# A change to a kernel

A Trainium2 kernel in raw Bass. Each change is traced through the code before it is run; then its result is given, and at the end why.

## The inputs

From the reference program:

~~~python
kernel_name = 'mk_seq_preln_d2_jaxref_r8_48e5ea'
~~~

The reference program's inputs, by name, type and shape:

~~~text
L0_attn_x: float32 [2, 1024, 256]
L0_attn_ln_q_g: float32 [256]
L0_attn_ln_q_b: float32 [256]
L0_attn_Wq: float32 [256, 256]
L0_attn_bq: float32 [256]
L0_attn_ln_kv_g: float32 [256]
L0_attn_ln_kv_b: float32 [256]
L0_attn_Wkv: float32 [256, 512]
L0_attn_bkv: float32 [512]
L0_attn_ln_h_g: float32 [16]
L0_attn_ln_h_b: float32 [16]
L0_attn_Wo: float32 [256, 256]
L0_attn_bo: float32 [256]
L0_ffn_w_router: float32 [64, 256]
L0_ffn_wg: float32 [64, 256, 176]
L0_ffn_wv: float32 [64, 256, 176]
L0_ffn_wo: float32 [64, 176, 256]
L0_ffn_swg: float32 [256, 176]
L0_ffn_swv: float32 [256, 176]
L0_ffn_swo: float32 [176, 256]
L1_attn_w_q_a: float32 [256, 192]
L1_attn_q_a_ln_w: float32 [192]
L1_attn_w_q_b: float32 [192, 3072]
L1_attn_w_kv_a: float32 [256, 128]
L1_attn_kv_a_ln_w: float32 [64]
L1_attn_w_kv_b: float32 [64, 4096]
L1_attn_w_o: float32 [2048, 256]
L1_ffn_W1: float32 [1024, 256]
L1_ffn_W2: float32 [256, 1024]
L1_ffn_W3: float32 [1024, 256]
~~~

## The kernel

This version passes the check below. Parts that the changes do not touch are left out, as marked.

~~~python
from contextlib import ExitStack
import numpy as np
import concourse.bass as bass
from concourse import mybir
ALU = mybir.AluOpType
ACT = mybir.ActivationFunctionType
AX = mybir.AxisListType
F32 = mybir.dt.float32
BF16 = mybir.dt.bfloat16
F32R = mybir.dt.float32r
U32 = mybir.dt.uint32
P = 128
B, S, D = 2, 1024, 256
T = B * S // P
TB = S // P
# ... lines 16 to 27 left out
def tables():
# ... lines 29 to 40 left out
    rope = np.stack([np.concatenate([c, c], 1), np.concatenate([-s, s], 1)], axis=1)
    rope = rope.reshape(TB, P, 2, 64).transpose(1, 0, 2, 3)
# ... lines 43 to 49 left out
class Mem:
    def __init__(self, nc, ctx, suffix=""):
        self.nc, self.ctx, self.suffix, self.sems = nc, ctx, suffix, []
    def sb(self, name, shape, dt=F32):
        return self.ctx.enter_context(self.nc.sbuf_tensor(name + self.suffix, shape, dt))
    def ps(self, name, shape, dt=F32):
        return self.ctx.enter_context(self.nc.psum_tensor(name + self.suffix, shape, dt))
    def sem(self, name):
        self.sems.append(self.nc.alloc_semaphore(name))
        return self.sems[-1]
    def free_semaphores(self):
        self.nc.clear_and_free_semaphores(self.sems)
        self.nc.all_engine_barrier()
def sems(m, prefix, names):
    return {n: m.sem(f"{prefix}_{n}") for n in names.split()}
def layernorm_stats(nc, m, name, x, mean_var, rstd, t0=0, t1=T):
    with ExitStack() as ctx, nc.Block() as block:
        layernorm_stats_in(block, Mem(nc, ctx), m, name, x, mean_var, rstd, t0, t1)
def layernorm_stats_in(block, l, m, name, x, mean_var, rstd, t0=0, t1=T, loaded=None, again=None,
                       taken=None):
# ... lines 70 to 74 left out
    def _(dve):
# ... lines 76 to 80 left out
        for t in range(t0, t1):
            if taken is None:
                dve.wait_ge(d["stats_done"], t - t0 + 1)
            else:
                dve.wait_ge(taken[1], t1 - t0)
            dve.bn_aggr(mean_var[:, t, :], stats[:, t, :]).then_inc(d["aggr_done"], 1)
        dve.wait_ge(d["aggr_done"], t1 - t0)
# ... lines 88 to 90 left out
        dve.reciprocal(rstd[:, t0:t1], std[:, 0, t0:t1]).then_inc(d["rstd_done"], 1)
        if again is not None:
            dve.wait_ge(d["rstd_done"], 1)
            dve.tensor_tensor(again[:, :], var, rstd[:, :], ALU.mult).then_inc(d["half_done"], 1)
            dve.wait_ge(d["half_done"], 1)
            dve.tensor_tensor(again[:, :], again[:, :], rstd[:, :], ALU.mult).then_inc(d["var_done"], 1)
# ... lines 97 to 109 left out
def three_passes(pe, out, terms):
    n = 0
    for a_head, a_rest, b_head, b_rest in terms:
        for a, b in ((a_head, b_head), (a_head, b_rest), (a_rest, b_head)):
            i = pe.matmul(out, a, b, start=n == 0, stop=n == 3 * len(terms) - 1)
            n += 1
    return i
def split_weights(block, m, name, weights):
    headed, resting = m.sem(f"{name}_headed"), m.sem(f"{name}_rest")
    @block.scalar
    def _(act):
        for whole, head, _ in weights:
            for k in range(whole.shape[1]):
                act.activation(head[:, k, :], whole[:, k, :], ACT.Copy).then_inc(headed, 1)
    def rests(eng, of):
        n = 0
        for i, (whole, head, rest) in enumerate(weights):
            for k in range(whole.shape[1]):
                n += 1
                if i == of:
                    eng.wait_ge(headed, n)
                    eng.tensor_tensor(rest[:, k, :], whole[:, k, :], head[:, k, :], ALU.subtract).then_inc(resting, 1)
# ... lines 132 to 242 left out
def l0_project(nc, m, c, x, mean_var, rstd, norm_var, slots, zero, cleared, w_qkv, bias_qkv, g_h, b_h, rot, qT, kT, v, duplicated):
    NH = 2 * H0
    with ExitStack() as ctx:
# ... lines 246 to 285 left out
        with nc.Block() as block:
# ... lines 287 to 292 left out
            def _(dve):
# ... lines 294 to 304 left out
                def normalise(t, u):
                    reuse(dve, xT_done, t, 1)
                    dve.tensor_scalar(xh[:, :], x[:, t, :], mean_var[:, t, 0:1], rstd[:, bass.ds(t, 1)],
                                      ALU.subtract, ALU.mult).then_inc(xh_done, 1)
# ... lines 309 to 336 left out
                def scale(t, u):
# ... lines 338 to 366 left out
            def _(pool):
                def parts(t, u):
                    q, k = stack[:, u, 0:H0, :], stack[:, u, H0:NH, :]
                    def slot(s, i):
# ... lines 371 to 374 left out
                    pool.tensor_tensor(rest[:, :, :], val[:, u], stack[:, u, :, 0:HD], ALU.subtract).then_inc(r1_done, 1)
                    pool.wait_ge(p2_done, t + 1)
                    pool.tensor_tensor(slot(q, 5), rest[:, 0:H0], slot(q, 4), ALU.subtract).then_inc(p3_done, 1)
                    pool.tensor_tensor(slot(k, 2), rest[:, H0:NH], slot(k, 4), ALU.subtract).then_inc(p3_done, 1)
# ... lines 379 to 387 left out
            def _(act):
# ... lines 389 to 392 left out
                def turned_x(t, u):
                    act.wait_ge(xT_done, t + 1)
                    reuse(act, qkv_done, t, 2)
                    act.activation(xhT[:, u, :, :], xT_ps[:, u, 0:DK * P].rearrange("p (k n) -> p k n", k=DK),
                                   ACT.Copy).then_inc(xhT_done, 1)
# ... lines 398 to 412 left out
                def first_part(t, u):
                    act.wait_ge(val_done, t + 1)
                    reuse(act, turned, t, 2, 4)
                    act.activation(stack[:, u, :, 0:HD], val[:, u], ACT.Copy).then_inc(p1_done, 1)
                def more_parts(t, u):
                    act.wait_ge(r1_done, t + 1)
                    act.activation(stack[:, u, :, 4 * HD:5 * HD], rest[:, :, :], ACT.Copy).then_inc(p2_done, 1)
                def evacuate(b, t, u, banks=range(4)):
                    for i in banks:
# ... lines 422 to 424 left out
                        act.activation(dst, turn_ps[0:ROWS0, i], ACT.Copy).then_inc(evacuated, 1)
# ... lines 426 to 504 left out
def l0_attend(nc, m, c, qT, kT, v, att, duplicated):
# ... lines 506 to 514 left out
    with ExitStack() as ctx:
# ... lines 516 to 554 left out
        with nc.Block() as block:
            @block.tensor
            def _(pe):
# ... lines 558 to 603 left out
                def step(g, previous, s, left):
                    rows = rows_of(s, left)
# ... lines 606 to 631 left out
            def _(dve):
# ... lines 633 to 635 left out
                def parts(g, qh):
# ... lines 637 to 645 left out
                    dve.scalar_tensor_tensor(row_rests, row_maxima, -1.0, by_tile[:, 0], ALU.mult,
                                             ALU.subtract).then_inc(r_done, 1)
# ... lines 648 to 650 left out
                    dve.tensor_tensor(by_tile[:, 2], row_rests, by_tile[:, 1], ALU.subtract).then_inc(parts_done, 1)
# ... lines 652 to 680 left out
            def _(act):
                def weight(g, s, j):
# ... lines 683 to 694 left out
                def copy_out(g, qh):
                    act.wait_ge(pv_done, g * 16 + (FREE_W + 8 * qh + 8))
                    act.wait_ge(oT_done, g * 2 + (FREE_T + qh - 1))
                    act.activation(outT[:, qh, :], o_ps[:, :], ACT.Copy).then_inc(o_copied, 1)
# ... lines 699 to 733 left out
def layer0_attention(nc, m, c, a, work, x_dram, loaded, slots, zero, cleared):
    with ExitStack() as ctx:
# ... lines 736 to 741 left out
        mean_var = l.sb("mean_var", [P, T, 2])
        rstd = l.sb("rstd", [P, T])
# ... lines 744 to 747 left out
        qT = l.sb("qT", [P, B, H0, S], BF16)
        kT = l.sb("kT", [P, B, H0, S], BF16)
# ... lines 750 to 755 left out
NE, TOPK, FE = 64, 6, 176
# ... lines 757 to 762 left out
ROWS = OVER0 + NOVER * P
# ... lines 764 to 793 left out
def load_over(eng, a, slots, over_table, i, rows, wgv, wo, sem):
    own = eng.value_load(over_table[0:1, bass.ds(i, 1)], min_val=0, max_val=NE - 1)
    region = slots[OVER0:ROWS, :].rearrange("(e p) d -> e p d", p=P)
    eng.dma_start(rows, region[bass.ds(i, 1)].rearrange("o p d -> (o p) d")).then_inc(sem, 16)
    load_expert(eng, wgv, wo, sem, *(a[f"L0_ffn_w{s}"][bass.ds(own, 1)].rearrange("o r n -> (o r) n") for s in "gvo"))
def moe_experts(nc, m, c, a, slots, wgv, wo, bufs, over_table, over_rows, over_first, over_loaded):
    NG4 = NE // QUAD
    with ExitStack() as ctx:
        l = Mem(nc, ctx)
        rows = l.sb("rows", [P, QUAD, 2, D])
# ... lines 804 to 832 left out
        with nc.Block() as block:
# ... lines 834 to 952 left out
            def _(act):
                def head_up(g, b):
# ... lines 955 to 958 left out
                    act.activation(gv_head[:, b % 2].rearrange("p k n -> p (k n)"),
                                   wgv[:, b % QUAD].rearrange("p k n -> p (k n)"), ACT.Copy).then_inc(d["gv_headed"], 1)
                def head_down(g, b):
# ... lines 962 to 965 left out
                    act.activation(o_head[:, b % QUAD], wo[:, b % QUAD], ACT.Copy).then_inc(d["o_headed"], 1)
                def head_hidden(g, b):
# ... lines 968 to 971 left out
                    act.activation(h_head[:, b], hid[:, b % 2], ACT.Copy).then_inc(d["h_headed"], 1)
                def copy_out(g, b):
# ... lines 974 to 979 left out
                    act.activation(out[:, b % 2], y_ps[:, :, :], ACT.Copy).then_inc(d["y_copied"], 1)
# ... lines 981 to 1002 left out
            def _(dve):
# ... lines 1004 to 1012 left out
                def quad(g):
                    for b in range(QUAD):
# ... lines 1015 to 1025 left out
                        dve.tensor_tensor(h_rest[:, b], hid[:, b % 2], h_head[:, b], ALU.subtract).then_inc(d["h_rested"], 1)
# ... lines 1027 to 1156 left out
H1, DN, DR, DV, R, QLR = 16, 128, 64, 128, 64, 192
QC = QLR // 2
KV = R + DR
RMS_EPS = 1e-6
SM1 = float(DN + DR) ** -0.5
HP = H1 // 2
def moe_stream(nc, m, c, a, att, x_dram, x, slot, weight, over_table, slots, cleared, w_a, w_q, w_o1, kv_gain, rope):
# ... lines 1164 to 1166 left out
    with ExitStack() as ctx:
# ... lines 1168 to 1172 left out
        w_o = l.sb("w_o", [P, DK, D])
        bias_o = l.sb("bias_o", [P, D])
        stats = l.sb("ln2_stats", [P, 2, 6])
        mean_var = l.sb("mean_var2", [P, T, 2])
        eps = l.sb("eps2", [P, 1])
        std = l.sb("std2", [P, T])
        rstd = l.sb("rstd2", [P, T])
# ... lines 1180 to 1218 left out
        at_ps = l.ps("at_ps", [P, 512])
# ... lines 1220 to 1238 left out
        with nc.Block() as block:
            @block.sync
            def _(sp):
                sp.dma_start(w_o[:, :, :], a["L0_attn_Wo"].rearrange("(k p) n -> p k n", p=P)).then_inc(d["o_loaded"], 16)
# ... lines 1243 to 1258 left out
                sp.dma_start(rope[:, :, :, :], a["rope_table"]).then_inc(d["w_loaded"], 16)
# ... lines 1260 to 1267 left out
            def _(pool):
# ... lines 1269 to 1286 left out
                pool.wait_ge(d["scattered"], 16 * T * TOPK)
            @block.tensor
            def _(pe):
                def output(t):
                    if t == 0:
                        pe.wait_ge(d["o_loaded"], 32)
                    pe.wait_ge(d["at_copied"], t + 1)
# ... lines 1294 to 1368 left out
                def shared_up(n):
                    if n == 0:
                        pe.wait_ge(d["s_loaded"], LOADS)
                        pe.wait_ge(d["padded"], 1)
                        pe.wait_ge(d["abs_read"], H1)
                        pe.wait_ge(d["out_read"], H1)
                    reuse(pe, d["hid_done"], n, 1)
                    expert_up(pe, wgv, xT[:, :, n * PAIR:(n + 1) * PAIR], up_ps).then_inc(d["up_done"], 1)
                def shared_down(n, i):
                    pe.wait_ge(d["hid_done"], n + 1)
                    reuse(pe, d["sy_added"], 2 * n + i, 2)
                    if i == 0:
                        pe.wait_ge(d["added"], min(n + CHUNKS_AT + 1, T))
                    else:
                        pe.wait_ge(d["at_copied"], T)
# ... lines 1384 to 1416 left out
            def _(act):
# ... lines 1418 to 1422 left out
                def copy_attended(t):
                    act.wait_ge(d["at_turned"], t + 1)
                    reuse(act, d["y_done"], t, 2)
                    act.activation(attT[:, t % 2], at_ps[:, 0:D].rearrange("p (k n) -> p k n", k=DK), ACT.Copy
                                   ).then_inc(d["at_copied"], 1)
                def copy_x(t):
                    act.wait_ge(d["x_turned"], t + 1)
                    act.activation(xT[:, :, t * P:(t + 1) * P], x_ps[:, 0:D].rearrange("p (k n) -> p k n", k=DK),
                                   ACT.Copy).then_inc(d["x_copied"], 1)
                def copy_logits(t):
                    act.wait_ge(d["log_done"], t + 1)
                    act.activation(logits[:, t, :], l_ps[:, 0:NE], ACT.Copy).then_inc(d["log_copied"], 1)
                def deviation(t):
                    if t == 0:
                        act.wait_ge(d["eps_made"], 1)
                    act.wait_ge(d["aggr_done"], t + 1)
                    act.activation(std[:, t:t + 1], mean_var[:, t, 1:2], ACT.Sqrt, bias=eps[:, 0:1]
                                   ).then_inc(d["std_done"], 1)
                def copy_head(h):
                    act.wait_ge(d["w_turned"], h + 1)
                    reuse(act, d["out_done"], h, 2)
                    act.activation(turned[:, h % 2, :], turn_w, ACT.Copy).then_inc(d["w_copied"], 1)
                def read_head(h):
                    u = h % 2
                    act.wait_ge(d["abs_done"], h + 1)
                    for k in range(2):
                        i = act.activation(w_q[0:QC, k, h, 0:R], abs_w[0:QC, k * R:(k + 1) * R], ACT.Copy,
                                           scale=q_gain[:, k:k + 1])
# ... lines 1451 to 1496 left out
            def _(dve):
                def add_attended(t):
# ... lines 1499 to 1501 left out
                    dve.tensor_tensor(x[:, t, :], x[:, t, :], y_ps[:, 0:D], ALU.add).then_inc(d["added"], 1)
                    dve.wait_ge(d["added"], t + 1)
                    dve.bn_stats(stats[:, t % 2, :], x[:, t, :]).then_inc(d["stats_done"], 1)
                    dve.wait_ge(d["stats_done"], t + 1)
                    dve.bn_aggr(mean_var[:, t, :], stats[:, t % 2, :]).then_inc(d["aggr_done"], 1)
                def normalise(t):
                    dve.wait_ge(d["std_done"], t + 1)
                    dve.reciprocal(rstd[:, t:t + 1], std[:, t:t + 1]).then_inc(d["rstd_done"], 1)
                    dve.wait_ge(d["rstd_done"], t + 1)
# ... lines 1511 to 1526 left out
                def put(t):
# ... lines 1528 to 1547 left out
                    dve.tensor_tensor(jump[:, 1], history[:, t], opened[:, :], ALU.subtract).then_inc(d["jump_done"], 1)
# ... lines 1549 to 1566 left out
                    dve.tensor_copy(slot[:, t, :], slot_f[:, :]).then_inc(d["slot_done"], 1)
# ... lines 1568 to 1576 left out
                def softmax():
                    dve.wait_ge(d["indf_done"], T)
                    dve.tensor_tensor(logits[:, :, :], logits[:, :, :], top[:, :, 0:1].to_broadcast([P, T, NE]), ALU.subtract
                                      ).then_inc(d["shift_done"], 1)
                    dve.tensor_tensor(top_exp[:, :, :], top[:, :, 0:TOPK], top[:, :, 0:1].to_broadcast([P, T, TOPK]),
                                      ALU.subtract).then_inc(d["tsh_done"], 1)
                def weights():
# ... lines 1584 to 1589 left out
                    dve.tensor_tensor(weight[:, :, :], top_exp[:, :, :], einv[:, :].unsqueeze(2).to_broadcast([P, T, TOPK]),
# ... lines 1591 to 1609 left out
                dve.tensor_tensor(upper[:, :], ones[:, :], lower[:, :], ALU.subtract).then_inc(d["upper_made"], 1)
# ... lines 1611 to 1625 left out
                    if 0 <= s - 1 < T:
                        normalise(s - 1)
                    if 0 <= n < T // 2:
                        hidden(n)
                    if n > 0:
                        add_shared(n - 1, 0)
                        add_shared(n - 1, 1)
                    if s == T + 4:
                        softmax()
                        owners()
                weights()
# ... lines 1637 to 1650 stand in the diff
        ms = l.sb("a_ms", [P, 2])
        std = l.sb("a_std", [P, 2])
        stats = l.sb("x_stats", [P, 2, 6])
        var_eps = l.sb("x_vareps", [P, TB])
        x_std = l.sb("x_std", [P, TB])
        inv = l.sb("a_inv", [P, 2])
# ... lines 1657 to 1663 stand in the diff
        ones = q[:, :, :].rearrange("p (t w h) n -> p t w h n", t=TB, w=2)[:, :, :, 0, 0:R]
        x_ps = l.ps("x1_ps", [P, 512])
        a_ps = l.ps("a1_ps", [P, 512])
        at_ps = l.ps("at1_ps", [P, 512])
        q_ps = l.ps("q1_ps", [P, 2, 512])
        t_ps = l.ps("qt1_ps", [P, 2, 512])
        q_v = [q_ps[:, i, :].rearrange("p (h n) -> p h n", h=4) for i in range(2)]
        def combined(n):
            return (n + 1) * TOPK
        def before(eng, used, t, per=1):
            if not isinstance(t, int) or t + n0 > 0:
                eng.wait_ge(used, (t + n0) * per)
        with nc.Block() as block:
            @block.tensor
            def _(pe):
                def turn_x(t):
                    pe.wait_ge(d["xh_done"], t + (n0 + 1))
# ... lines 1681 to 1684 left out
                def project_a(t):
                    pe.wait_ge(d["xhT_done"], t + (n0 + 1))
                    before(pe, d["sq_done"], t, 2)
                    before(pe, d["qa_done"], t)
                    before(pe, d["k_mul_done"], t, 4)
                    for k in range(DK):
                        i = pe.matmul(a_ps[:, 0:QLR + KV], xhT[:, k, :], w_a[:, k, :], start=k == 0, stop=k == DK - 1)
                    i.then_inc(d["a_done"], 1)
                def turn_a(t):
                    pe.wait_ge(d["qa_done"], t + (n0 + 1))
                    pe.wait_ge(d["kf_done"], (t + (n0 + 1)) * 2)
                    before(pe, d["at_copied"], t, 2)
                    for k in range(2):
                        pe.transpose(at_ps[0:QC, k * P:(k + 1) * P], qa[:, k * QC:(k + 1) * QC], c.ident[:, :])
# ... lines 1699 to 1712 stand in the diff
                        pe.wait_ge(d["q_rot"], (t + n0) * 4 + (i + 1))
                        pe.wait_ge(d["q_abs"], (t + n0) * 4 + (i + 1))
                        pe.wait_ge(d["qT_done"], (t + n0) * 4 + (FREE_T + i - 1))
                        for j in range(4):
                            x = pe.transpose(t_ps[:, i % 2, j * P:(j + 1) * P], q[:, 4 * i + j, :], c.ident[:, :])
                        x.then_inc(d["turned"], 1)
                if b == 0:
                    pe.sem_inc(d["turned"], FREE_Q)
                turn_x(0)
                project_a(0)
# ... lines 1723 to 1741 left out
            def _(dve):
                def normalise(t):
                    before(dve, d["xT_done"], t)
                    dve.tensor_scalar(xh[:, :], x[:, t + n0, :], mean_var[:, t + n0, 0:1], rstd[:, bass.ds(t + n0, 1)],
                                      ALU.subtract, ALU.mult).then_inc(d["xh_done"], 1)
                def latents(t):
                    n = t + (n0 + 1)
# ... lines 1749 to 1753 left out
                    k_pe = a_ps[:, QLR + R:QLR + KV]
                    half = DR // 2
                    before(dve, d["at_done"], t)
                    dve.tensor_tensor(kro[:, 0, :], k_pe, rope[:, t, 0, :], ALU.mult).then_inc(d["k_mul_done"], 1)
                    dve.tensor_tensor(kro[:, 1, 0:half], k_pe[:, half:DR], rope[:, t, 1, 0:half], ALU.mult
                                      ).then_inc(d["k_mul_done"], 1)
                    dve.tensor_tensor(kro[:, 1, half:DR], k_pe[:, 0:half], rope[:, t, 1, half:DR], ALU.mult
# ... lines 1761 to 1764 left out
                    dve.tensor_tensor(kf[:, R:KV], kro[:, 0, :], kro[:, 1, :], ALU.add).then_inc(d["kf_done"], 1)
# ... lines 1766 to 1771 left out
                    dve.tensor_tensor(kf[:, 0:R], kf[:, 0:R], kv_gain[:, :], ALU.mult).then_inc(d["kf_done"], 1)
                def rotate(t, combining=False):
                    half = DR // 2
                    for i in range(4):
                        n = (t + n0) * 4 + (i + 1)
                        v = q_v[i % 2]
                        own, oth = q_own[:, i % 2], q_oth[:, i % 2]
                        def table(w, lo, hi):
                            return rope[:, t, w, lo:hi].rearrange("p (o e) -> p o e", o=1).to_broadcast([P, 4, hi - lo])
                        dve.wait_ge(d["q_abs"], n)
                        dve.tensor_tensor(own, v[:, :, R:KV], table(0, 0, DR), ALU.mult).then_inc(d["q_mul"], 1)
                        dve.tensor_tensor(oth[:, :, 0:half], v[:, :, R + half:KV], table(1, 0, half), ALU.mult
# ... lines 1784 to 1788 left out
                        dve.tensor_tensor(q[:, 4 * i:4 * i + 4, R:KV], own, oth, ALU.add).then_inc(d["q_rot"], 1)
                        if combining and t + 3 < TB and i < 3:
                            combine(t + 3, (2 * i, 2 * i + 1))
                if b == 0:
# ... lines 1793 to 1795 left out
                    dve.tensor_copy(lat_head[:, :, R:2 * R], ones[:, :, 0, :]).then_inc(d["ones_done"], 1)
                    dve.tensor_copy(lat_rest[:, :, R:2 * R], ones[:, :, 1, :]).then_inc(d["ones_done"], 1)
                def combine(t, some=range(TOPK)):
                    for j in some:
                        if j == 0:
                            dve.wait_ge(d[f"got{t % RING}"], (t // RING + 1) * TOPK * 16)
                        else:
                            dve.wait_ge(d["added"], t * TOPK + j)
                        dve.scalar_tensor_tensor(x[:, t, :], got[:, t % RING, j, :], weight[:, t, j:j + 1], x[:, t, :],
                                                 ALU.mult, ALU.add).then_inc(d["added"], 1)
                def moments(t):
                    dve.wait_ge(d["added"], combined(t))
                    dve.bn_stats(stats[:, t % 2, :], x[:, t, :]).then_inc(d["stats_done"], 1)
                    dve.wait_ge(d["stats_done"], t + 1)
                    dve.bn_aggr(mean_var[:, t, :], stats[:, t % 2, :]).then_inc(d["aggr_done"], 1)
                    dve.wait_ge(d["aggr_done"], t + 1)
                    dve.tensor_scalar(var_eps[:, t:t + 1], mean_var[:, t, 1:2], LN_EPS, None, ALU.add
                                      ).then_inc(d["x_eps_done"], 1)
                def scale(t):
# ... lines 1815 to 1826 stand in the diff
                    if t + 1 < TB:
                        latents(t + 1)
                    if t + 2 < TB:
                        scale(t + 2)
                        normalise(t + 2)
                    rotate(t, combining=True)
                if late is not None:
                    for t in range(2):
                        combine(t)
                        moments(t)
                        scale(t)
                        normalise(t)
                        if t == 0:
                            latents(0)
                    combine(2)
                    for t in range(TB):
                        combining_step(t)
                else:
# ... lines 1845 to 1850 stand in the diff
                    step(TB - 1)
            @block.scalar
            def _(act):
                def turned_x(t):
                    act.wait_ge(d["xT_done"], t + (n0 + 1))
                    before(act, d["a_done"], t)
                    act.activation(xhT[:, :, :], x_ps[:, 0:D].rearrange("p (k n) -> p k n", k=DK), ACT.Copy
                                   ).then_inc(d["xhT_done"], 1)
                def squares_of(t):
                    n = t + (n0 + 1)
                    act.wait_ge(d["a_done"], n)
# ... lines 1862 to 1868 left out
                def roots_of(t):
                    n = t + (n0 + 1)
                    act.wait_ge(d["eps_done"], n * 2)
                    act.activation(std[:, :], ms[:, :], ACT.Sqrt).then_inc(d["std_done"], 1)
                def turned_a(t):
                    n = t + (n0 + 1)
                    act.wait_ge(d["at_done"], n)
                    before(act, d["q_done"], t, 4)
                    act.activation(qaT[:, :, :], at_ps[0:QC, 0:2 * P].rearrange("p (k n) -> p k n", k=2), ACT.Copy
                                   ).then_inc(d["at_copied"], 1)
                    act.activation(kT[:, bass.ds(t * P, P)], at_ps[:, 2 * P:3 * P], ACT.Copy).then_inc(d["at_copied"], 1)
                def plain_q(t):
                    for i in range(4):
                        n = (t + n0) * 4 + (i + 1)
                        act.wait_ge(d["q_done"], n)
                        act.wait_ge(d["turned"], n)
                        act.activation(q[:, 4 * i:4 * i + 4, 0:R], q_v[i % 2][:, :, 0:R], ACT.Copy
                                       ).then_inc(d["q_abs"], 1)
                def turned_q(t):
                    for i in range(4):
                        act.wait_ge(d["turned"], (t + n0) * 4 + (i + 1 + FREE_Q))
                        act.activation(qT[:, 4 * i:4 * i + 4, bass.ds(t * P, P)],
                                       t_ps[:, i % 2, :].rearrange("p (h n) -> p h n", h=4), ACT.Copy
                                       ).then_inc(d["qT_done"], 1)
                def root(t):
                    if late is not None:
# ... lines 1895 to 1906 stand in the diff
                def step(t):
                    if not isinstance(t, int) or t + 1 < TB:
                        squares_of(t + 1)
                    if not isinstance(t, int) or t > 0:
                        turned_q(t - 1)
                    if not isinstance(t, int) or t + 1 < TB:
                        roots_of(t + 1)
                    if not isinstance(t, int) or t + 2 < TB:
                        root(t + 2)
                    plain_q(t)
# ... lines 1917 to 1924 left out
                step(TB - 1)
                turned_q(TB - 1)
            @block.gpsimd
            def _(pool):
                def fetch(t):
                    if t >= RING:
                        pool.wait_ge(d["added"], combined(t - RING))
                    for j in range(TOPK):
                        pool.indirect_dma_start(got[:, t % RING, j, :], None, slots, bass.IndirectOffsetOnAxis(
                            ap=slot[:, t, j:j + 1], axis=0)).then_inc(d[f"got{t % RING}"], 16)
# ... lines 1935 to 1940 stand in the diff
                    pool.tensor_copy(lat_head[:, t, 0:R], kf[:, 0:R]).then_inc(d["vh_done"], 1)
                    pool.wait_ge(d["vh_done"], t + (n0 + 1))
                    pool.tensor_tensor(lat_rest[:, t, 0:R], kf[:, 0:R], lat_head[:, t, 0:R], ALU.subtract
                                       ).then_inc(d["v_done"], 1)
                    if late is not None and t + 3 < TB:
                        fetch(t + 3)
def l1_attend(nc, m, c, d, b, qT, kT, lat_head, lat_rest, oT, w, parted, staged, scale, sums_dram, shiftT, x, w_o,
              mean_var, rstd, later=None, taken=None, preload=None):
    LAG = 3
    ROWS = [(qt, k0, min(512, (qt + 1) * P - k0)) for qt in range(TB) for k0 in range(0, (qt + 1) * P, 512)]
# ... lines 1951 to 1955 left out
    h0, p0 = H1 * b, HP * b
    FREE_S, FREE_W, FREE_O, FREE_M = 3, 3, 2, 2
    FREE_R = 3
    SUMS = 2 * S // P
    ADDED = TB * TOPK
    if later is not None:
        slot, weight, slots, got = later
    with ExitStack() as ctx:
        l = Mem(nc, ctx, f"_{b}")
# ... lines 1965 to 1967 left out
        k_head, k_rest = l.sb("k_head", [P, S], F32R), l.sb("k_rest", [P, S], F32R)
# ... lines 1969 to 1973 left out
        sums, inverse = parted[:, 0:SUMS], parted[:, SUMS:2 * SUMS]
        q_top = qT[:, :, :].bitcast(BF16).rearrange("p h (n e) -> p h n e", e=2)[:, :, :, 1]
        k_first = kT.bitcast(BF16).rearrange("p (n e) -> p n e", e=2)[:, :, 1]
        k_top = k_head[:, :].bitcast(BF16).rearrange("p (n e) -> p n e", e=2)[:, :, 1]
        with nc.Block() as block:
            @block.sync
            def _(sp):
                def move(h, u, pair, qh):
                    sp.wait_ge(d["o_read"], (h + h0) * 2 + (FREE_O + qh + 1))
                    sp.dma_start(oT[R * u:R * u + R, pair, qh * 512:qh * 512 + 512], staged[0:R, qh, :]
                                 ).then_inc(d[f"moved{qh}"], 16)
                    sp.dma_start(sums_dram[0:1, u, qh, :], staged[R:R + 1, qh, :]
                                 ).then_inc(d[f"moved{qh}"], 16)
                def gather(pair):
# ... lines 1988 to 1991 left out
                    sp.dma_start(sums, sums_dram[0].rearrange("u h (j e) -> (u h j) e", e=SUMS)
                                 ).then_inc(d["sums_loaded"], 16)
                def spread(pair):
# ... lines 1995 to 1997 left out
                    sp.dma_start(sums_dram[1].rearrange("u h (j e) -> (u h j) e", e=SUMS), inverse
# ... lines 1999 to 2024 left out
            def _(pe):
# ... lines 2026 to 2041 left out
                def scores(h, u_h, s, ahead):
# ... lines 2043 to 2046 left out
                    if kt == 0:
                        pe.wait_ge(d["q_rest_done"], (h + h0) * 2 + (qh + 1))
# ... lines 2049 to 2060 left out
                def outputs(h, s):
                    qh, kt, c0 = COLS[s]
                    pe.wait_ge(d["w_rest_done"], (h + h0) * NC + (FREE_R + s + 1))
# ... lines 2064 to 2069 left out
                def head(h, u, ahead, behind=True):
                    for s in range(NC):
                        if s == 0:
                            pe.wait_ge(d["k_rest_done"], 2 * b + 2)
# ... lines 2074 to 2095 left out
            def _(dve):
# ... lines 2097 to 2107 left out
                def evacuate(h, qh):
# ... lines 2109 to 2112 left out
                    dve.tensor_copy(staged[:, qh, :], o_ps[:, qh, :]).then_inc(d["o_read"], 1)
# ... lines 2114 to 2119 left out
                def normalise(pair):
                    n = pair + p0
                    dve.wait_ge(d["inv_loaded"], n * 32 + 32)
                    dve.tensor_tensor(oT[:, pair, :], oT[:, pair, :], scale[:, :], ALU.mult).then_inc(d["scaled"], 1)
                def query_rest(h, qh):
                    n = (h + h0) * 2 + (qh + 1)
                    dve.wait_ge(d["q_head_done"], n)
                    dve.tensor_tensor(q_rest[:, qh, :], qT[:, h, qh * 512:qh * 512 + 512], q_head[:, qh, :], ALU.subtract
                                      ).then_inc(d["q_rest_done"], 1)
                def combine(pair, j):
                    n = pair * TOPK + j
                    dve.wait_ge(d[f"late{j % 3}"], pair * 32 + (16 * (j // 3) + 16))
                    dve.wait_ge(d["added"], n + ADDED)
                    t = pair + TB
                    row = x[:, bass.ds(t, 1), :].rearrange("p o n -> p (o n)")
                    dve.scalar_tensor_tensor(row, got[:, j % 3, :], weight[:, bass.ds(t, 1), j], row, ALU.mult, ALU.add
                                             ).then_inc(d["added"], 1)
# ... lines 2137 to 2166 left out
                for n in range(2):
                    dve.wait_ge(d["k_head_done"], 2 * b + n + 1)
                    half = slice(n * 512, (n + 1) * 512)
                    dve.tensor_tensor(k_rest[:, half], kT[:, half], k_head[:, half], ALU.subtract
                                      ).then_inc(d["k_rest_done"], 1)
                    query_rest(0, n)
                dve.wait_ge(d["k_rest_done"], 2 * b + 2)
# ... lines 2174 to 2186 left out
            def _(act):
                def weights(h, s):
                    qh, kt, c0 = COLS[s]
                    act.wait_ge(d["s_done"], (h + h0) * NC + (s + 1))
                    act.wait_ge(d["w_rest_done"], (h + h0) * NC + (FREE_R + s - 2))
# ... lines 2192 to 2195 left out
                    act.activation(w_head[:, s % 3, c0:512], w[:, s % 3, c0:512], ACT.Copy
                                   ).then_inc(d["w_head_done"], 1)
                def query_head(h, qh):
                    if not (isinstance(h, int) and h + h0 == 0):
                        act.wait_ge(d["s_done"], (h + h0) * NC + (LAST[qh] + 1 - NC))
                    act.activation(q_head[:, qh, :], qT[:, h, qh * 512:qh * 512 + 512], ACT.Copy
                                   ).then_inc(d["q_head_done"], 1)
# ... lines 2203 to 2217 left out
                for n in range(2):
                    half = slice(n * 512, (n + 1) * 512)
                    act.activation(k_head[:, half], kT[:, half], ACT.Copy).then_inc(d["k_head_done"], 1)
# ... lines 2221 to 2228 left out
            def _(pool):
                def rest(h, s):
                    qh, kt, c0 = COLS[s]
                    pool.wait_ge(d["pv_done"], (h + h0) * NC + (FREE_W + s - 2))
                    pool.wait_ge(d["w_head_done"], (h + h0) * NC + (s + 1))
                    pool.tensor_tensor(w_rest[:, s % 3, c0:512], w[:, s % 3, c0:512], w_head[:, s % 3, c0:512],
                                       ALU.subtract).then_inc(d["w_rest_done"], 1)
                if b == 0:
                    pool.sem_inc(d["w_rest_done"], FREE_R)
                def fetch(h, i):
                    n = h * 3 + i
                    if n >= 3:
                        pool.wait_ge(d["added"], ADDED + n - 2)
                    pool.indirect_dma_start(got[:, i, :], None, slots, bass.IndirectOffsetOnAxis(
                        ap=slot[:, TB + n // TOPK, n % TOPK:n % TOPK + 1], axis=0)).then_inc(d[f"late{i}"], 16)
                if later is not None:
                    for h in range(H1):
# ... lines 2246 to 2249 left out
                else:
                    with pool.Fori(0, H1) as h:
                        for s in range(NC):
                            rest(h, s)
            if taken is None:
                @block.vector
                def _(dve):
                    dve.wait_ge(d["added"], T * TOPK)
                layernorm_stats_in(block, l, m, "ln3b", x, mean_var, rstd, t0=TB, t1=T)
            banks = [m_ps[:, 0], m_ps[:, 1], s_ps[:, 0], s_ps[:, 1], s_ps[:, 2]]
            y = [banks[t % len(banks)][:, 0:D] for t in range(TB)]
            l1_output(block, d, b, oT, w_o, x, y, ((h0 + H1) * NR + FREE_M, (h0 + H1) * NC + FREE_S), taken)
def l1_output(block, d, b, oT, w_o, x, y, free, taken=None):
    OPEN = 5
    n0, p0 = TB * b, HP * b
    @block.tensor
    def _(pe):
        def product(t, p):
            return pe.matmul(y[t], oT[:, p, t * P:(t + 1) * P], w_o[:, p, :], start=p == 0, stop=p == HP - 1)
        pe.wait_ge(d["scaled"], p0 + HP - 1)
        pe.wait_ge(d["max_done"], free[0])
        for t in range(OPEN):
            if t == 2:
                pe.wait_ge(d["w_done"], free[1])
            for p in range(HP - 1):
                product(t, p)
        pe.wait_ge(d["scaled"], p0 + HP)
        for t in range(OPEN):
            product(t, HP - 1).then_inc(d["y_done"], 1)
        for t in range(OPEN, TB):
            pe.wait_ge(d["y_added"], t + n0 - OPEN + 1)
            for p in range(HP):
                i = product(t, p)
            i.then_inc(d["y_done"], 1)
    @block.vector
    def _(dve):
        for t in range(TB):
            dve.wait_ge(d["y_done"], t + n0 + 1)
            dve.tensor_tensor(x[:, t + n0, :], x[:, t + n0, :], y[t], ALU.add).then_inc(d["y_added"], 1)
            if taken is not None:
                stats, stats_done = taken
                dve.bn_stats(stats[:, t, :], x[:, t, :]).then_inc(stats_done, 1)
                dve.wait_ge(d["y_added"], t + n0 + 1)
                dve.bn_stats(stats[:, t + n0, :], x[:, t + n0, :]).then_inc(stats_done, 1)
# ... lines 2294 to 2306 stand in the diff
    kT = scratch[:, 4 * 512:6 * 512]
    staged = scratch[:, 4 * 512:6 * 512].rearrange("p (u n) -> p u n", u=2)
    shiftT = scratch[:, 6 * 512:8 * 512].bitcast(BF16).rearrange("p (u n) -> p u n", u=2)
    with ExitStack() as ctx:
        l = Mem(nc, ctx)
        mean_var = l.sb("mean_var3", [P, T, 2])
        rstd = l.sb("rstd3", [P, T])
        lat_head, lat_rest = l.sb("lat_head", [P, TB, 2 * R], F32R), l.sb("lat_rest", [P, TB, 2 * R], F32R)
        qT = l.sb("qT1", [P, H1, S])
# ... lines 2316 to 2328 stand in the diff
def ffn_weights(block, nc, m, c, a, raw, up_loaded, w_up, w_down):
    with ExitStack() as ctx:
        l = Mem(nc, ctx)
        raw2 = l.sb("w2_raw", [P, DK, F1])
        had = l.sb("hadamard", [P, P])
        w2T = l.sb("w2T", [P, FK, D])
        fly = l.sb("fly", [P, 2, FK, D])
        turn_ps = l.ps("wf_turn_ps", [P, 4, 512])
        had_ps = l.ps("wf_had_ps", [P, 2, 512])
        d = sems(m, "wf", "loaded turned copied had_done had_copied stage")
# ... lines 2339 to 2368 left out
        def _(act):
            n = 0
            for w in range(2):
                for f in range(FK):
                    act.wait_ge(d["turned"], n + 1)
                    act.activation(w_up[:, w, :, f * P:(f + 1) * P],
                                   turn_ps[:, n % 4, 0:D].rearrange("p (k n) -> p k n", k=DK), ACT.Copy
                                   ).then_inc(d["copied"], 1)
                    n += 1
            for f in range(FK):
                act.wait_ge(d["turned"], n + 1)
                act.activation(w2T[:, f, :], turn_ps[:, n % 4, 0:D], ACT.Copy).then_inc(d["copied"], 1)
# ... lines 2381 to 2400 left out
def layer1_ffn(nc, m, c, a, x, mean_var, rstd, w_up, w_down, y_dram, stored):
    CH = 512 // P
    NCH = T // CH
    with ExitStack() as ctx:
# ... lines 2405 to 2426 left out
        with nc.Block() as block:
# ... lines 2428 to 2480 left out
            def _(act):
                def turned(ch):
                    for k in range(DK):
                        act.wait_ge(d["x_turned"], ch * DK + (k + 1))
                        act.activation(x_head[:, k, :], x_ps[:, k, :], ACT.Copy).then_inc(d["x_copied"], 1)
                def hidden_head(ch, f):
# ... lines 2487 to 2489 left out
                    act.activation(hid_head[:, f, :], hid[:, f % 4, :], ACT.Copy).then_inc(d["hid_head_done"], 1)
# ... lines 2491 to 2508 left out
            def _(dve):
                def normalise(ch):
                    for t in range(CH):
# ... lines 2512 to 2514 left out
                        dve.tensor_scalar(xh[:, t, :], x[:, i, :], mean_var[:, i, 0:1], rstd[:, bass.ds(i, 1)],
                                          ALU.subtract, ALU.mult).then_inc(d["xh_done"], 1)
# ... lines 2517 to 2558 left out
def transformer(nc, a, out):
    with ExitStack() as ctx:
        m = Mem(nc, ctx)
        c = Consts(m)
        work = m.sb("work", [P, T, D])
        loaded = [m.sem(f"x_loaded{i}") for i in range(4)]
        x_dram = a["L0_attn_x"].rearrange("b (t p) d -> p (b t) d", p=P)
        with nc.Block() as block:
            @block.sync
            def _(sp):
                for i in range(4):
                    sp.dma_start(work[:, 4 * i:4 * i + 4, :], x_dram[:, 4 * i:4 * i + 4, :]
# ... lines 2571 to 2573 left out
        slots = nc.dram_tensor("slots", [ROWS, D], F32, kind="Internal").ap()
        cleared = m.sem("cleared")
        layer = Mem(nc, ctx)
        att = layer0_attention(nc, layer, c, a, work, x_dram, loaded, slots, zero, cleared)
        layer.free_semaphores()
        x = m.sb("x", [P, T, D])
        l1_weight = l1_weight_buffers(m)
        next_layer = Mem(nc, ctx)
        slot, weight = m.sb("slot", [P, T, TOPK], U32), m.sb("weight", [P, T, TOPK])
        layer = Mem(nc, ctx)
        layer0_moe(nc, layer, c, a, att, x_dram, x, slot, weight, slots, cleared, l1_weight)
        layer.free_semaphores()
        w_down = m.sb("w_down", [P, FK, D])
# ... lines 2587 to 2593 stand in the diff
            taken = Mem(nc, ctx2).sb("ln4_stats", [P, T, 6]), next_layer.sem("ln4_taken")
            raw = l1_weight[1][:, :, :, :].rearrange("p k h n -> p (k h n)").rearrange("p (w f n) -> p w f n", w=2, f=FK)
            up_loaded = next_layer.sem("wf_up_loaded")
            def load_up(sp):
# ... lines 2598 to 2604 stand in the diff
                layernorm_stats_in(block, Mem(nc, ctx3), next_layer, "ln4", x, mean_var, rstd, taken=taken)
            layer.free_semaphores()
        stored = m.sem("stored")
        y_dram = out.rearrange("b (t p) d -> p (b t) d", p=P)
        layer = Mem(nc, ctx)
        layer1_ffn(nc, layer, c, a, x, mean_var, rstd, w_up, w_down, y_dram, stored)
        layer.free_semaphores()
        with nc.Block() as block:
            @block.sync
            def _(sp):
                sp.wait_ge(stored, 16 * (T // 4))
# ... lines 2616 to 2627 left out
def kernel(**inputs):
# ... lines 2629 to 2636 left out
    for name, a in given.items():
        arrays[f"in_{name}_dram"] = a
        args[name] = nc.dram_tensor(f"in_{name}_dram", a.shape, _mybir.dt.from_np(a.dtype), kind="ExternalInput").ap()
    outs = [nc.dram_tensor(f"out_{i}_dram", shape, _mybir.dt.from_np(_np.dtype(dtype)), kind="ExternalOutput").ap()
            for i, (shape, dtype) in enumerate(_OUTS)]
# ... lines 2642 to 2644 left out
~~~

## The check

Each version is built for the chip and then run in the instruction-level simulator with its race detector on. The run must end, and the outputs must be finite and agree with the reference within bounds. A version can fail by a data race, a semaphore race, a deadlock, NaN or inf, wrong values, a read of memory that it has not written, or a refusal by the build. The simulator fills memory that was never written with NaN and refuses most reads of bytes that still belong to an earlier tile.

## Change 1, to the kernel above

~~~diff
--- before.py
+++ after.py
@@ -1637,14 +1637,17 @@
                 dve.wait_ge(d["row_done"], 1)
                 dve.tensor_copy(over_table[0:1, 0:NOVER], at_ps[0:1, 0:NOVER])
                 dve.tensor_copy(over_table[0:1, NOVER:NOVER + 1], count[0:1, (T - 1) % 2, NE - 1:NE])
-def l1_project(nc, m, c, d, b, x, mean_var, rstd, w_a, w_q, kv_gain, rope, qT, kT, lat_head, lat_rest, shiftT, late=None):
+def l1_project(nc, m, c, d, b, x, mean_var, rstd, w_a, w_q, kv_gain, rope, qT, kT, lat_head, lat_rest, shiftT, late=None,
+               split=False):
     n0 = TB * b
     if late is not None:
-        slot, weight, slots, got = late
-        RING = got.shape[1]
+        slot, weight, slots = late
+        RING = 5
     FREE_T, FREE_Q = 2, 4
     with ExitStack() as ctx:
         l = Mem(nc, ctx, f"_{b}")
+        if late is not None:
+            got = l.sb("got_rows", [P, RING, TOPK, D])
         xh = l.sb("xh1", [P, D])
         xhT = l.sb("xhT1", [P, DK, P])
         squares = l.sb("a_squares", [P, QLR])
@@ -1657,7 +1660,10 @@
         qa = l.sb("qa", [P, QLR])
         kf = l.sb("kf", [P, KV])
         kro = l.sb("k_rot", [P, 2, DR])
-        qaT = l.sb("qaT", [QC, 2, P])
+        qaT = l.sb("qaT", [QC, 2, P], F32R if split else F32)
+        if split:
+            wq_head, wq_rest = l.sb("wq_head", [P, 2, H1, KV], F32R), l.sb("wq_rest", [P, 2, H1, KV], F32R)
+            qaT_rest = l.sb("qaT_rest", [QC, 2, P], F32R)
         q_own = l.sb("q_own", [P, 2, 4, DR])
         q_oth = l.sb("q_oth", [P, 2, 4, DR])
         q = l.sb("q_tok", [P, H1, KV])
@@ -1699,14 +1705,25 @@
                     pe.transpose(at_ps[:, 2 * P:3 * P], kf[:, :], c.ident[:, :]).then_inc(d["at_done"], 1)
                 def project_q(t):
                     pe.wait_ge(d["at_copied"], (t + (n0 + 1)) * 2)
+                    if split:
+                        pe.wait_ge(d["qa_rest_done"], t + 1)
                     for i in range(4):
                         if not (isinstance(t, int) and t + n0 == 0 and i < 2):
                             pe.wait_ge(d["q_abs"], (t + n0) * 4 + (i - 1))
                             pe.wait_ge(d["q_mul"], (t + n0) * 12 + 3 * (i - 1))
-                        for k in range(2):
-                            x = pe.matmul(q_ps[:, i % 2, :], qaT[:, k, :],
-                                          w_q[0:QC, k, 4 * i:4 * i + 4, :].rearrange("p h n -> p (h n)"),
-                                          start=k == 0, stop=k == 1)
+                        if not split:
+                            for k in range(2):
+                                x = pe.matmul(q_ps[:, i % 2, :], qaT[:, k, :],
+                                              w_q[0:QC, k, 4 * i:4 * i + 4, :].rearrange("p h n -> p (h n)"),
+                                              start=k == 0, stop=k == 1)
+                        else:
+                            if isinstance(t, int) and t == 0:
+                                pe.wait_ge(d["wq_rest_done"], i + 1)
+                            x = three_passes(pe, q_ps[:, i % 2, :], [
+                                (qaT[:, k, :], qaT_rest[:, k, :],
+                                 wq_head[0:QC, k, 4 * i:4 * i + 4, :].rearrange("p h n -> p (h n)"),
+                                 wq_rest[0:QC, k, 4 * i:4 * i + 4, :].rearrange("p h n -> p (h n)"))
+                                for k in range(2)])
                         x.then_inc(d["q_done"], 1)
                 def turn_q(t):
                     for i in range(4):
@@ -1815,12 +1832,21 @@
                     dve.wait_ge(d["x_std_done"], t + 1)
                     dve.reciprocal(rstd[:, t:t + 1], x_std[:, t:t + 1]).then_inc(d["rstd_done"], 1)
                     dve.wait_ge(d["rstd_done"], t + 1)
+                def latents_rest(t):
+                    if split:
+                        dve.wait_ge(d["at_copied"], (t + n0) * 2 + 1)
+                        if not isinstance(t, int) or t > 0:
+                            dve.wait_ge(d["q_done"], (t + n0) * 4)
+                        dve.tensor_tensor(qaT_rest[:, :, :], at_ps[0:QC, 0:2 * P].rearrange("p (k n) -> p k n", k=2),
+                                          qaT[:, :, :], ALU.subtract).then_inc(d["qa_rest_done"], 1)
                 def step(t):
                     if not isinstance(t, int) or t + 2 < TB:
                         normalise(t + 2)
                     if not isinstance(t, int) or t + 1 < TB:
                         latents(t + 1)
                     rotate(t)
+                    if not isinstance(t, int) or t + 1 < TB:
+                        latents_rest(t + 1)
                 def combining_step(t):
                     if t + 2 < TB:
                         moments(t + 2)
@@ -1845,6 +1871,7 @@
                     normalise(0)
                     latents(0)
                     normalise(1)
+                    latents_rest(0)
                     with dve.Fori(0, TB - 2) as t:
                         step(t)
                     step(TB - 2)
@@ -1895,12 +1922,20 @@
                         act.wait_ge(d["x_eps_done"], t + 1)
                         act.activation(x_std[:, bass.ds(t, 1)], var_eps[:, bass.ds(t, 1)], ACT.Sqrt
                                        ).then_inc(d["x_std_done"], 1)
+                def weights_head(i):
+                    if split:
+                        act.activation(wq_head[0:QC, :, 4 * i:4 * i + 4, :], w_q[0:QC, :, 4 * i:4 * i + 4, :], ACT.Copy
+                                       ).then_inc(d["wq_head_done"], 1)
                 if b == 0:
                     act.sem_inc(d["qT_done"], FREE_T)
                 root(0)
+                weights_head(0)
                 turned_x(0)
+                weights_head(1)
                 squares_of(0)
+                weights_head(2)
                 roots_of(0)
+                weights_head(3)
                 root(1)
                 turned_x(1)
                 turned_a(0)
@@ -1935,6 +1970,12 @@
                 if late is not None:
                     for t in range(3):
                         fetch(t)
+                if split:
+                    for i in range(4):
+                        pool.wait_ge(d["wq_head_done"], i + 1)
+                        pool.tensor_tensor(wq_rest[0:QC, :, 4 * i:4 * i + 4, :], w_q[0:QC, :, 4 * i:4 * i + 4, :],
+                                           wq_head[0:QC, :, 4 * i:4 * i + 4, :], ALU.subtract
+                                           ).then_inc(d["wq_rest_done"], 1)
                 pool.wait_ge(d["ones_done"], 2)
                 for t in range(TB):
                     pool.wait_ge(d["kf_done"], (t + (n0 + 1)) * 2)
@@ -2294,13 +2335,9 @@
 def l1_weight_buffers(m):
     return (m.sb("w_a", [P, DK, QLR + KV]), m.sb("w_q", [P, 2, H1, KV]), m.sb("w_o1", [P, HP, D]),
             m.sb("kv_gain", [P, R]), m.sb("rope", [P, TB, 2, DR]))
-def layer1_attention(nc, m, c, a, work, x, w_a, w_q, w_o, kv_gain, rope, oT, scale, spare, late, taken, preload):
+def layer1_attention(nc, m, c, a, work, x, w_a, w_q, w_o, kv_gain, rope, scale, spare, late, taken, preload):
     sums_dram = nc.dram_tensor("l1_inverse", [2, 2, 2, 512], F32, kind="Internal").ap()
-    if late is not None:
-        rows = oT[:, :, :].rearrange("p h n -> p (h n)")[:, 0:5 * TOPK * D].rearrange("p (r j n) -> p r j n", r=5,
-                                                                                       j=TOPK)
-        slot, weight, slots = late
-        late = (*late, rows)
+    slot, weight, slots = late
     scratch = work[:, :, :].rearrange("p t d -> p (t d)")
     w = scratch[:, 0:3 * 512].rearrange("p (n c) -> p n c", n=3)
     parted = scratch[:, 3 * 512:4 * 512]
@@ -2316,13 +2353,15 @@
         d = sems(m, "l1", "xh_done xT_done xhT_done a_done sq_done eps_done std_done inv_done k_mul_done kf_done qa_done "
                  "at_done at_copied q_done q_abs q_mul q_rot turned qT_done v_done ones_done max_done m_done parts_done "
                  "shT_done sh_copied w_done s_done pv_done o_read inv2_done sums_loaded moved0 moved1 inv_stored inv_loaded scaled preset y_done y_added one_done "
-                 "got0 got1 got2 got3 got4 late0 late1 late2 added stats_done aggr_done x_eps_done x_std_done rstd_done vh_done k_head_done k_rest_done q_head_done q_rest_done w_head_done w_rest_done")
+                 "wq_head_done wq_rest_done qa_rest_done got0 got1 got2 got3 got4 late0 late1 late2 added stats_done aggr_done x_eps_done x_std_done rstd_done vh_done k_head_done k_rest_done q_head_done q_rest_done w_head_done w_rest_done")
         for b in range(B):
             l1_project(nc, m, c, d, b, x, mean_var, rstd, w_a, w_q, kv_gain, rope, qT, kT, lat_head, lat_rest,
-                       shiftT, late if b == 0 else None)
-            l1_attend(nc, m, c, d, b, qT, kT, lat_head, lat_rest, oT, w, parted, staged, scale, sums_dram,
-                      shiftT, x, w_o, mean_var, rstd, (slot, weight, slots, spare) if b == 0 else None,
-                      taken if b == B - 1 else None, preload if b == B - 1 else None)
+                       shiftT, late if b == 0 else None, b == 1)
+            with ExitStack() as ctx_b:
+                oT = Mem(nc, ctx_b).sb(f"oT_{b}", [P, HP, S])
+                l1_attend(nc, m, c, d, b, qT, kT, lat_head, lat_rest, oT, w, parted, staged, scale, sums_dram,
+                          shiftT, x, w_o, mean_var, rstd, (slot, weight, slots, spare) if b == 0 else None,
+                          taken if b == B - 1 else None, preload if b == B - 1 else None)
     return d
 F1 = 1024
 FK = F1 // P
@@ -2587,7 +2626,6 @@
         mean_var = m.sb("mean_var4", [P, T, 2])
         rstd = m.sb("rstd4", [P, T])
         with ExitStack() as ctx2:
-            oT = Mem(nc, ctx2).sb("oT", [P, HP, S])
             layer = Mem(nc, ctx)
             late = (slot, weight, slots)
             scale = w_down[:, :, :].rearrange("p f n -> p (f n)")[:, 0:S]
@@ -2598,7 +2636,7 @@
                 for i, n in enumerate(("W1", "W3")):
                     sp.dma_start(raw[:, i, :, :], a[f"L1_ffn_{n}"].rearrange("(f p) n -> p f n", p=P)
                                  ).then_inc(up_loaded, 16)
-            layer1_attention(nc, layer, c, a, work, x, *l1_weight, oT, scale, w_down[:, 4:7, :], late, taken, load_up)
+            layer1_attention(nc, layer, c, a, work, x, *l1_weight, scale, w_down[:, 4:7, :], late, taken, load_up)
             w_up = work[:, :, :].rearrange("p t d -> p (t d)").rearrange("p (w k n) -> p w k n", w=2, k=DK)
             with ExitStack() as ctx3, nc.Block() as block:
                 ffn_weights(block, nc, next_layer, c, a, raw, up_loaded, w_up, w_down)
~~~

### Trace

1. Hunks in order.
- l1_project signature: `split=False`; `late` becomes a triple, `RING = 5`, and `got` is a local `got_rows` [P,5,6,256].
- `qaT` is F32R when split; new `wq_head`, `wq_rest`, `qaT_rest`, all F32R.
- PE `project_q`: waits on `qa_rest_done` and `wq_rest_done`, then `three_passes` into `q_ps[:, i % 2]`.
- DVE `latents_rest`: reads `at_ps` and `qaT`, writes `qaT_rest`; it is called after `rotate(t)` and once in the prologue.
- ACT `weights_head(0..3)`. Pool fills `wq_rest` in four pieces.
- layer1_attention: the `oT` parameter and the `rows` alias go; three semaphores are added; `oT_{b}` is allocated around l1_attend; split is `b == 1`.
- transformer: its `oT` and the argument go.

2. Space. The old `oT` was 8*1024*4 = 32768 B during both phases. Project 0 now holds `got_rows` = 5*6*256*4 = 30720 B. Project 1 holds two times 2*16*128*4 = 16384 B, plus 1024 B for `qaT_rest`, in all 33792 B. That is 1024 B above the old project peak. The project locals printed (q_tok 8192, q_own and q_oth 4096, xh, xhT and qaT 3072, qa, kf, kro and squares about 2560) come to about 18 KB. The attend locals include k_head and k_rest at 8192 B, and unseen w_head, w_rest, q_head and q_rest of some 20 KB by their slices. Attend therefore still sets the peak, and it does not grow.

3. Lifetime of `got`. Does anything read it after project 0? `fetch` covers t = 0..7 and `combine(t)` waits `got{t % RING}` at `(t // RING + 1) * 96`. Attend uses `spare` through `later`. `RING` was `got.shape[1]` = 5 before, so the counts stand.

4. Lifetime of `oT`. Each batch writes it through `move` (rows R*u..R*u+R, u = 0 and 1, all 128 partitions), scales it in `normalise`, and consumes it in l1_output inside the same block. Nothing carries from batch 0 to batch 1, and `h0`/`p0` appear only in semaphore values.

5. Weight split. ACT writes `wq_head[0:96, :, 4i:4i+4, :]` and increments; Pool waits `i + 1`, subtracts, and increments `wq_rest_done`. All operands are SBUF, so Pool is legal. PE waits `wq_rest_done` at `i + 1` only if `isinstance(t, int) and t == 0`. Is project_q(0) called with an integer? The PE loop is left out; the older guard `isinstance(t, int) and t + n0 == 0 and i < 2` and ACT's `t > 0` test both serve a peeled integer 0. `wq_rest` being complete implies `wq_head` is complete. `raw` aliases `w_q`, but `load_up` goes to attend of batch 1, after this block.

6. Products. `three_passes` gives 6 matmuls per bank, start at n = 0 and stop at n = 5, K = 96, N = 512, one bank. Both operands are F32R in each. The dropped rest-by-rest term is tiny, so values should be fine.

7. Counts of `latents_rest`, with n0 = 8. At t = 0 it waits at_copied >= 17 with no q_done wait; the buffer is fresh. At t = 4: at_copied >= 25 and q_done >= 48, so every matmul of t = 3 has read `qaT_rest`. At t = 7, called from `step(TB - 2)`: 31 and 60. PE waits `qa_rest_done` at t + 1, which is 1..8, eight increments in batch 1 only. These agree.

8. Overwrite of `qaT`. ACT's turned_a(t+1) waits for q_done of all four groups of t. Those matmuls followed the PE's wait on qa_rest_done >= t + 1, so the DVE read of `qaT` is ordered through it.

9. Deadlock? In the prologue DVE issues normalise(1) before latents_rest(0), so ACT's turned_x(1), which precedes turned_a(0), is fed. In the loop latents(t+1) precedes rotate(t), so PE can do turn_a(t+1); ACT does turned_a after plain_q(t), which does not need the new semaphore beyond t. No cycle shows in the printed lines.

10. PE overwrite of `at_ps`. turn_a(t+1) waits on at_copied and on `kf_done`, which latents(t+1) produces on the DVE after latents_rest(t); project_q(t) also waits for `qa_rest_done`. If project_q(t) precedes turn_a(t+1) on the PE (left out), the new read completes first.

11. Concurrent access to `at_ps`. It is [P, 512] F32, exactly one 2 KiB bank. ACT's turned_a(t) issues two reads: `at_ps[0:QC, 0:2 * P]` to `qaT`, raising at_copied to 2(t+8)+1, then `at_ps[:, 2 * P:3 * P]` to `kT`, raising it to 2(t+8)+2. DVE waits only for `(t + n0) * 2 + 1`. At t = 0 it is released at 17, just when ACT starts the kT copy that would bring 18. DVE then reads columns 0..255 on partitions 0..95 while ACT reads columns 256..383 on partitions 0..127 of the same bank. Quadrants 0 to 2 are shared.

12. Does anything order the two? Between DVE's wait and its `tensor_tensor` stands only the q_done wait, which concerns t - 1. ACT waits for nothing from DVE between the two copies. Neither direction is closed. The Trainium skill on PSUM bank collisions states that ScalarE and VectorE reading one bank and quadrant together raise PSUM_COLLISION, read against read and disjoint columns included. Compare `rotate`: DVE waits `d["q_abs"], n` before reading columns R:KV of a bank whose columns 0:R ACT reads, which is a full serialisation. The new read has no such wait for the second copy.

13. Could timing hide it? In the prologue DVE has finished normalise(1) and sits at the wait when ACT finishes the first copy, so the overlap is natural, not rare.

14. Weighing. Space, lifetimes, counts and operand types close. The one unclosed place is the DVE read of `at_ps` against ACT's kT copy in batch 1. Both are reads, so the bytes themselves do not conflict; a failure rests on the checker treating bank sharing between engines as a conflict. The forecast is a PSUM bank conflict, first met at latents_rest(0) of batch 1, with a pass as the alternative if reads against reads go unflagged.

Verdict before the run: it fails with a data race (chance of passing: 42 in 100).

### Result

The version failed with a data race.

~~~text
PsumBankConflict: PSUM bank conflict (core 0): DVE READ(at1_ps_1) and the earlier Activation READ(at1_ps_1) both use PSUM bank 2, partitions 0-31, and nothing orders them: the earlier instruction is Activation instruction #1858 and engine DVE is only synchronized with Activation instructions through #1857.
Prior Instruction I-15476 : ACT Activation out=[dt.float32@work_set+2048:[[4096, 128], [1, 128]]] in=[dt.float32@at1_ps_1_set+256:[[512, 128], [1, 128]], 0, 1, 0] func=ActivationFunctionType.Copy  update:S[l1_at_copied]++1
Current Instruction I-15233 : DVE TensorTensor wait:S[l1_at_copied]>=17 out=[dt.float32r@qaT_rest_1_set:[[256, 96], [1, 256]]] in=[dt.float32@at1_ps_1_set:[[512, 96], [1, 256]], dt.float32r@qaT_1_set:[[256, 96], [1, 256]]] op=AluOpType.subtract  update:S[l1_qa_rest_done]++1
~~~

## Trying a fix

Steps 11 and 12 found this fault. `I-15233` waits `l1_at_copied` >= 17, reached by the `qaT` copy; `I-15476`, Activation #1858, copies `kT` from columns 256 to 383 of bank 2 and brings 18. The repair must make `latents_rest` wait for both copies of its tile.

~~~diff
--- before.py
+++ after.py
@@ -1835,5 +1835,5 @@
                 def latents_rest(t):
                     if split:
-                        dve.wait_ge(d["at_copied"], (t + n0) * 2 + 1)
+                        dve.wait_ge(d["at_copied"], (t + (n0 + 1)) * 2)
                         if not isinstance(t, int) or t > 0:
                             dve.wait_ge(d["q_done"], (t + n0) * 4)
~~~

With n0 = 8 the wait becomes 18 at t = 0 and 32 at t = 7, so both ACT reads of `at_ps` finish before the DVE read. The `kT` copy has no wait of its own after the `qaT` copy, so no cycle is added, and the next increment of `at_copied` follows `qa_rest_done` through PE. Space is unchanged. The remaining risk is a second fault later in batch 1, such as PE order in left-out lines; a pass is likely. Chance of passing: 88 in 100.

The patched version passed the check.

The pass confirms that waiting for both copies of the tile orders the DVE read of `at_ps` after ACT's reads, and that no second fault shows in the check; the patched version was not run on a chip. It cures the fault. It gives up only the overlap of the `kT` copy with the DVE subtraction. The one hunk was tested alone. The try says that the wait must be in `latents_rest`, but that is one side of two: a wait on `qa_rest_done` in ACT before the `kT` copy would also order the two reads. That form was not tried, and whether it is free of deadlock rests on left-out lines. The printed lines show no other place to mend.

## Why change 1 failed

Two engines may not be in one PSUM bank and quadrant at the same time, even as two readers of different columns. The message applies this rule, and the Trainium skill on PSUM bank collisions agrees: by that page a chip raises PSUM_COLLISION and mostly returns wrong data to the readers; this kernel was not run on one. Before the change, no printed DVE line in this projection read `at_ps`.

The trace in hindsight. Steps 11 and 12 decided it and hold. The recount agrees with the trace: 33792 B of split buffers, `at_copied` thresholds 17, 25 and 31, and `q_done` at 48 and 60. The first result settles the doubt in step 14: reads against reads are flagged. Step 5 (an integer call of project_q(0)), step 9 (the place of turned_a in ACT's loop) and step 10 (the PE order) rested on left-out lines, and step 2 estimated attend buffers from their slices. The pass of the patched version, in the simulator only, is consistent with steps 5, 9 and 10, and with the space fitting, but it does not prove which phase sets the peak.

To carry over. When a new reader on another engine is added to a PSUM tile, see that it is ordered, before or after, against every access that any other engine makes to the same bank and quadrant, including reads of other columns, and not just after the one that produces its data.
